# A change to a kernel

A Trainium2 kernel in raw Bass. Each change is traced through the code before it is run; then its result is given, and at the end why.

## The inputs

The reference program's inputs, by name, type and shape:

~~~text
x: float32 [4, 512, 512]
ctx_512: float32 [4, 512, 128]
L0_xattn_q_norm_w: float32 [512]
L0_xattn_k_norm_w: float32 [128]
L0_xattn_w_out: float32 [512, 512]
L0_ffn_W_router: float32 [512, 8]
L0_ffn_W_gate: float32 [512, 1376]
L0_ffn_W_up: float32 [512, 1376]
L0_ffn_W_down: float32 [1376, 512]
L0_ffn_sA_gate: float32 [512, 8]
L0_ffn_sB_gate: float32 [8, 1376]
L0_ffn_sA_up: float32 [512, 8]
L0_ffn_sB_up: float32 [8, 1376]
L0_ffn_sA_down: float32 [1376, 8]
L0_ffn_sB_down: float32 [8, 512]
L0_ffn_A_gate: float32 [8, 512, 8]
L0_ffn_B_gate: float32 [8, 8, 1376]
L0_ffn_A_up: float32 [8, 512, 8]
L0_ffn_B_up: float32 [8, 8, 1376]
L0_ffn_A_down: float32 [8, 1376, 8]
L0_ffn_B_down: float32 [8, 8, 512]
L0_ffn_expert_bias: float32 [8]
L1_xattn_W_k: float32 [128, 128]
L1_xattn_b_k: float32 [128]
L1_xattn_ln_gamma: float32 [512]
L1_xattn_ln_beta: float32 [512]
L1_ffn_router_w: float32 [64, 512]
L1_ffn_w_gate: float32 [64, 512, 192]
L1_ffn_w_up: float32 [64, 512, 192]
L1_ffn_w_down: float32 [64, 192, 512]
~~~

## The kernel

This version passes the check below. Parts that the changes do not touch are left out, as marked.

~~~python
import concourse.bass as bass
from concourse import mybir
F32 = mybir.dt.float32
F32R = mybir.dt.float32r
BF16 = mybir.dt.bfloat16
U32 = mybir.dt.uint32
ALU = mybir.AluOpType
ACT = mybir.ActivationFunctionType
AX = mybir.AxisListType.X
P = 128
B, T, C = 4, 512, 512
NT = T // P
# ... lines 13 to 27 left out
E1, K1, F1, CAP = 64, 8, 192, 128
# ... lines 29 to 31 left out
NTOK = B * T
# ... lines 33 to 36 left out
class Chain:
    def __init__(self, engine, sem, per, base=0):
        self.engine, self.sem, self.per, self.base, self.n = engine, sem, per, base, 0
    def __call__(self, instruction):
        self.n += 1
        instruction.then_inc(self.sem, 1)
        self.engine.wait_ge(self.sem, self.base + self.n)
    def post(self, instruction):
        self.n += 1
        instruction.then_inc(self.sem, 1)
        return self.n
    def need(self, n):
        self.engine.wait_ge(self.sem, self.base + n)
    def end(self):
        assert self.n == self.per, (self.sem, self.n, self.per)
def build(nc, x, ctx_in, w, out, hx, acc):
# ... lines 53 to 64 left out
    PS = nc.alloc_psum_tensor("PS", [P, 8 * 512], F32)
    def bank(i, a=0, b=512, parts=P):
        return PS[0:parts, i * 512 + a:i * 512 + b]
    projected = PS[:, 2 * 512:4 * 512].rearrange("p (t c) -> p t c", t=NT)[:, :, 0:PJ]
    ident = sb("ident", [P, P])
# ... lines 70 to 133 left out
    def prob(t, n):
        base, tile = {3: (0, P3), 2: (0, P2), 1: (0, P3), 0: (2 * T, P3)}[t]
        width = (t + 1) * P
        return tile[:, base + n * width:base + (n + 1) * width]
# ... lines 138 to 171 left out
    MK = sb("MK", [P, NT, E1])
# ... lines 173 to 199 left out
    names = ("x_loaded ctx_loaded rev_loaded f_in f_out f_dve alone_dve alone_pool alone_pe alone_sp "
             "qab_ready q_ready k_ready norm_in norm_out ctxT_ps ctxT_sb kvT_ps kv_ps kv_act kv_row "
             "stack_ready stack_T stack_sb_a s_ps s_max p_ready ring_ps ring_a ring_d pv_ps out_sb sums_inv o_ready "
             "oT_hi oT_lo oT_last_hi oT_last_lo op_ps x1_ready "
             "xn_ready xT_ps xT_hi xT_lo pj_ps sig_ready lg_ready lx_ps lx_hi lx_lo wxT_ps wxT_sb "
             "wg_hi wg_lo wd_hi wd_lo gate_ps up_ps sil_ready hid_ready hh_ready hl_ready dn_ps ha_ps "
             "ld_ready ld_hi ld_lo ffn_ps x2_ready "
             "xn3_ready xT3_ps xT3_sb o1_ps o1_sb sim_ps y_ready e_ready x3_ready "
             "xn4_ready xT4_ps xT4_sb lgt_ps lgt_max lgt_exp mk_ready mk_ps key_ready "
             "gates_ready hx_stored out_stored dve_step  g_dve g_pool list_dve").split()
    S = {n: sem(n) for n in names}
    w_loaded = [sem("w_loaded0"), sem("w_loaded1")]
    M = {n: sem("m_" + n) for n in ("idx xgt_ps xgt_sb gu_ps sil wc hm_twice hm hmt_ps hmt_sb y_ps y_sb added".split())}
    scattered = [sem("scattered_even"), sem("scattered_odd")]
    acc_zeroed, combined = sem("acc_zeroed"), sem("combined")
    tables_loaded, setup_loaded, setup_dve, setup_act, tables_made = (sem(n) for n in (
        "tables_loaded", "setup_loaded", "setup_dve", "setup_act", "tables_made"))
    CONSTANTS = [(ident, w["ident"]), (identb, w["identb"]), (mask_qk, w["mask_qk"]),
# ... lines 218 to 224 stand in the diff
        def heads(ap, a, b):
            return ap.rearrange("p (h d) -> p h d", h=nh)[:, :, a:b]
        def table(ap, a, b):
            return ap[:, t, a:b].unsqueeze(1).broadcast_to([P, nh, b - a])
        yield engine.tensor_tensor(heads(tab_c[:, t, :], 0, HD), heads(wt[:, :], 0, HD), table(c_, 0, HD), ALU.mult)
        yield engine.tensor_tensor(heads(tab_s[:, t, :], 0, ROT), heads(wt[:, :], ROT, HD), table(s_, 0, ROT), ALU.mult)
        yield engine.tensor_tensor(heads(tab_s[:, t, :], ROT, HD), heads(wt[:, :], 0, ROT), table(s_, ROT, HD), ALU.mult)
    def alone(engine, name):
        engine.sem_inc(S["alone_" + name], 1)
    def list_round(dve, n, c):
        step = Chain(dve, S["list_dve"], 6, n * 6)
        for h in range(2):
            src, dst = KEYS[h], KEYS[1 - h]
            alone(dve, "dve")
            step(dve.max(next8[:, :], src[:, :]))
            alone(dve, "dve")
            step(dve.match_replace(dst[:, :], next8[:, :], src[:, :], -1.0))
            step(dve.tensor_copy(LST[:, bass.ds(16 * c + 8 * h, 8)], next8[:, :]))
        step.end()
# ... lines 244 to 248 left out
    def turning_order(tail):
        order = []
        for g in range(G):
# ... lines 252 to 269 left out
            if tail and g == G - 1:
                order += [("xT4", 0, "a"), ("xT4", 1, "a")]
# ... lines 272 to 274 left out
            if tail and g == G - 1:
                order += [("xT4", 2, "a"), ("xT4", 3, "a")]
# ... lines 277 to 282 left out
    class Ring:
        def __init__(self, order, banks, a, ps, by_act, by_dve):
            self.order, self.banks, self.a = order, banks, a
            self.base = {"ring_ps": ps, "ring_a": by_act, "ring_d": by_dve, "o_ready": G * a}
            self.at = {unit[:-1]: i for i, unit in enumerate(order)}
        def bank(self, *unit):
            return self.banks[self.at[unit] % len(self.banks)]
        def count(self, at, by):
            return sum(unit[-1] == by for unit in self.order[:at + 1])
        def turn(self, engine, *unit):
            engine.wait_ge(S["ring_ps"], 1 + self.base["ring_ps"] + self.at[unit] + 1)
        def wait_out(self, engine, at):
            by = self.order[at][-1]
            name = {"a": "ring_a", "d": "ring_d", "o": "o_ready"}[by]
            engine.wait_ge(S[name], 1 + self.base[name] + self.count(at, by))
        def out(self, engine, *unit):
            self.wait_out(engine, self.at[unit])
# ... lines 300 to 302 left out
        def all_out(self, engine, units):
            for by, name in (("a", "ring_a"), ("d", "ring_d"), ("o", "o_ready")):
                counts = [self.count(self.at[unit], by) for unit in units if self.order[self.at[unit]][-1] == by]
                if counts:
                    engine.wait_ge(S[name], 1 + self.base[name] + max(counts))
# ... lines 308 to 310 left out
    def ring(a):
        if a == 0:
            return Ring(ALONE, (4, 5, 7), 0, 0, 0, 0)
        return Ring(BESIDE, (7, 4, 5), a, len(ALONE) - len(BESIDE) + len(BESIDE) * a,
                    *(turned_by(ALONE, by) - turned_by(BESIDE, by) + turned_by(BESIDE, by) * a for by in "ad"))
    with nc.Block() as block:
        @block.sync
        def _(sp):
# ... lines 319 to 330 left out
            sp.dma_start(bk_col[:, :], w["bk"].rearrange("(p a) -> p a", a=1)).then_inc(setup_loaded, 16)
            for dst, src, n in ((gam, w["gamma"], T), (bet, w["beta"], T), (ebias, w["ebias"], E0)):
                sp.dma_start(dst[:, :], bcast(src, n)).then_inc(setup_loaded, 16)
            sp.wait_ge(setup_dve, 1)
            sp.dma_start(hx[NTOK:ROWS, :], ZR[:, :]).then_inc(S["hx_stored"], 16)
            sp.dma_start(out[NTOK:ROWS, :], ZR[:, 0:C]).then_inc(S["out_stored"], 16)
            for t in range(ROWS // P):
                sp.dma_start(acc[t * P:(t + 1) * P, :], ZR[:, 0:C]).then_inc(acc_zeroed, 16)
            sp.wait_ge(acc_zeroed, 16 * (ROWS // P))
            alone(sp, "sp")
            def feed(b):
                last = b == B - 1
                sp.wait_ge(S["pv_ps"], 1 + G * (b + 1))
                alone(sp, "sp")
                sp.wait_ge(S["x1_ready"], 1 + NT * (b + 1))
                alone(sp, "sp")
                sp.dma_start(WRAW[0][:, :], w["ffn"][0:P, :]).then_inc(w_loaded[0], 16)
                sp.dma_start(WRAW[1][:, :], w["ffn"][P:2 * P, :]).then_inc(w_loaded[1], 16)
                if not last:
# ... lines 350 to 355 stand in the diff
                def load_w(f, slot):
                    sp.wait_ge(S["wg_hi"], 1 + b * NF + f - 1)
                    sp.wait_ge(S["wg_lo"], 1 + b * NF + f - 1)
                    sp.wait_ge(S["wd_hi"], 1 + b * NF + f - 1)
                    sp.wait_ge(S["wd_lo"], 1 + b * NF + f - 1)
                    alone(sp, "sp")
                    sp.dma_start(WRAW[slot][:, :], w["ffn"][span(f, P), :]).then_inc(w_loaded[slot], 16)
                with sp.Fori(1, NF // 2) as i:
                    load_w(2 * i, 0)
                    load_w(2 * i + 1, 1)
                load_w(NF - 1, 0)
# ... lines 367 to 378 stand in the diff
        def _(pool):
            for name in S:
                if name not in BY_DMA:
                    pool.sem_inc(S[name], 1)
            for name in M:
                pool.sem_inc(M[name], 1)
            def front_power(fb, n):
                pool.wait_ge(S["f_in"], 1 + 2 * fb + n)
                if n == 1:
                    ins = pool.tensor_tensor(finv[:, :], fvar[:, :], mhalf[:, :], ALU.pow)
                else:
                    ins = pool.tensor_tensor(fms[:, :], fvar2[:, :], mhalf[:, 0:NT], ALU.pow)
                ins.then_inc(S["f_out"], 1)
            def front_q(fb, t, qab=(QA, QB)):
                pool.wait_ge(S["qab_ready"], 1 + NT * fb + t + 1)
                if not isinstance(t, int):
                    alone(pool, "pool")
                pool.tensor_tensor(QR[:, row(t), :], qab[0].unsqueeze(1), qab[1].unsqueeze(1), ALU.add).then_inc(S["q_ready"], 1)
            gstep = Chain(pool, S["g_pool"], POOL_G)
            def stack_keys(gi, g):
                gstep.base, gstep.n = gi * POOL_G, 0
                kin = KR[:, :, cols(g, HD)].unsqueeze(2).broadcast_to([P, NT, 2, HD])
                ks = KS[:, :, :].rearrange("p t (r s d) -> p t r s d", r=2, s=2)
                alone(pool, "pool")
                gstep(pool.tensor_copy(ks[:, :, :, 0, :].bitcast(F32R), kin))
                alone(pool, "pool")
                pool.tensor_tensor(ks[:, :, :, 1, :], kin, ks[:, :, :, 0, :], ALU.subtract).then_inc(S["stack_ready"], 1)
            def stack_query(gi, g, n):
                gstep.base, gstep.n = gi * POOL_G, n + 1
# ... lines 408 to 410 left out
                alone(pool, "pool")
                pool.tensor_tensor(qs[:, :, 1, :, :], qin, qs[:, :, 0, :, :], ALU.subtract).then_inc(S["stack_ready"], 1)
            def stacks(gi, g, n0=0, n1=HPG):
# ... lines 414 to 417 left out
                if n1 == HPG:
                    gstep.end()
# ... lines 420 to 435 left out
            def normed(b, n, dst, ready):
                pool.wait_ge(S["norm_out"], 1 + 4 * b + n)
                alone(pool, "pool")
# ... lines 439 to 441 left out
            def split_output(a, g):
                pool.wait_ge(S["o_ready"], 1 + a * G + g + 1)
                alone(pool, "pool")
                pool.tensor_copy(OTH[:, row(g), :], OT[:, row(g % 2), :]).then_inc(S["oT_hi"], 1)
                pool.wait_ge(S["oT_hi"], 1 + (G - 1) * a + g + 1)
                alone(pool, "pool")
                pool.tensor_tensor(OTL[:, row(g), :], OT[:, row(g % 2), :], OTH[:, row(g), :],
                                   ALU.subtract).then_inc(S["oT_lo"], 1)
            def ffn(b):
                last = b == B - 1
# ... lines 452 to 455 left out
                def hid_split(slot):
                    alone(pool, "pool")
# ... lines 458 to 476 left out
                alone(pool, "pool")
# ... lines 478 to 482 left out
            turns = ring(0)
# ... lines 484 to 491 left out
            for b in range(B - 1):
                a, turns = b + 1, ring(b + 1)
# ... lines 494 to 514 left out
            ffn(B - 1)
            for n in (2, 3, 4):
                power(B - 1, n)
            pool.wait_ge(S["norm_out"], 1 + 4 * B)
        @block.scalar
        def _(act):
# ... lines 521 to 524 left out
            def first_group(fb):
                for item, bk in enumerate(FIRST_STACKS):
                    act.wait_ge(S["stack_T"], 1 + 5 * fb + item + 1)
                    act.activation(([KST] + QST)[item][:, :], bank(bk), ACT.Copy).then_inc(S["stack_sb_a"], 1)
# ... lines 529 to 536 left out
            def attention(a, turns, b):
# ... lines 538 to 564 left out
                for g in range(G):
# ... lines 566 to 597 left out
                    if tail and g == 3:
                        normed_T("xT4", 0)
                        normed_T("xT4", 1)
# ... lines 601 to 607 left out
                    if tail and g == 3:
                        normed_T("xT4", 2)
                        normed_T("xT4", 3)
# ... lines 611 to 621 left out
            def softmax_exp(b):
                act.wait_ge(S["lgt_max"], 1 + b + 1)
                act.activation(SC[:, :, :], SC[:, :, :], ACT.Exp).then_inc(S["lgt_exp"], 1)
            def keys_values(a):
                act.wait_ge(S["ctxT_ps"], 1 + a + 1)
                act.activation(UN[:, :], bank(0), ACT.Copy).then_inc(S["ctxT_sb"], 1)
                act.wait_ge(S["kvT_ps"], 1 + a + 1)
                act.activation(KVT[:, :], bank(0), ACT.Identity, bias=bk_col[:, 0:1]).then_inc(S["kv_act"], 1)
                act.wait_ge(S["kv_ps"], 1 + a + 1)
                act.activation(KV[:, :, :], bank(0).rearrange("p (t d) -> p t d", t=NT),
                               ACT.Copy).then_inc(S["kv_row"], 1)
            def ffn(b):
                act.wait_ge(S["op_ps"], 1 + NT * (b + 1))
                for t in range(NT):
                    act.wait_ge(S["xT_ps"], 1 + NT * b + t + 1)
                    act.activation(XTH[:, :, t * P:(t + 1) * P], bank(4 + t).rearrange("p (k q) -> p k q", k=KC),
                                   ACT.Copy).then_inc(S["xT_hi"], 1)
                N0, N1 = NF // 2 + 1, NF // 2
                def wg_hi(f, slot, loads):
# ... lines 641 to 646 stand in the diff
                    act.activation(WHI[slot][:, WD:WCOLS], WRAW[slot][:, WD:WCOLS], ACT.Copy).then_inc(S["wd_hi"], 1)
                def silu(f):
                    act.wait_ge(S["gate_ps"], 1 + b * NF + f + 1)
                    act.wait_ge(S["hid_ready"], 1 + b * NF + f)
                    act.activation(SIL[:, :], bank(0), ACT.Silu).then_inc(S["sil_ready"], 1)
                def chunk(f, slot, next_loads):
                    if next_loads is not None:
                        act.wait_ge(S["up_ps"], 1 + b * NF + f)
                        wg_hi(f + 1, 1 - slot, next_loads)
                    if not (isinstance(f, int) and f < 2):
                        act.wait_ge(S["dn_ps"], 1 + b * NF + f - 1)
                    wd_hi(slot)
                    silu(f)
                for h in range(2):
                    act.wait_ge(S["lx_ps"], 1 + 2 * b + h + 1)
                    act.activation(LXH[:, h, :], bank(6 + h, parts=LR), ACT.Copy).then_inc(S["lx_hi"], 1)
                act.wait_ge(S["wxT_ps"], 1 + b + 1)
                act.activation(WXT[:, :], bank(3, parts=LR), ACT.Copy).then_inc(S["wxT_sb"], 1)
# ... lines 665 to 675 left out
                    act.activation(XTF[:, :, t * P:(t + 1) * P], bank(t).rearrange("p (k q) -> p k q", k=KC),
                                   ACT.Copy).then_inc(S["xT3_sb"], 1)
                act.wait_ge(S["o1_ps"], 1 + 1)
                act.activation(OT1[:, :], bank(4), ACT.Copy, scale=float(C) ** -0.5).then_inc(S["o1_sb"], 1)
                for t in range(NT):
                    act.wait_ge(S["y_ready"], 1 + NT * b + t + 1)
                    act.activation(Y[:, t, :], Y[:, t, :], ACT.Exp, bias=nmx[:, t:t + 1],
                                   accum_out=ssum[:, t:t + 1]).then_inc(S["e_ready"], 1)
                for t in range(NT):
                    act.wait_ge(S["xT4_ps"], 1 + t + 1)
                    act.activation(XTF[:, :, t * P:(t + 1) * P], bank(4 + t).rearrange("p (k q) -> p k q", k=KC),
                                   ACT.Copy).then_inc(S["xT4_sb"], 1)
            first_group(0)
            attention(0, ring(0), None)
            keys_values(0)
            for b in range(B - 1):
# ... lines 692 to 698 stand in the diff
            softmax_exp(B - 1)
# ... lines 700 to 706 stand in the diff
                instruction.then_inc(S[name], 1)
                dve.wait_ge(S[name], 1 + value)
            def front_norms(fb):
                fstep.base, fstep.n = fb * KSTEPS["f_dve"], 0
                dve.wait_ge(S["ctx_loaded"], 16 * (fb + 1))
                dve.wait_ge(S["x_loaded"], 16 * (fb + 1))
                alone(dve, "dve")
                for i in range(2 * NT):
                    ins = dve.bn_stats(FST6[:, i, :], CTX[:, i, :] if i < NT else XIN[:, i - NT, :])
                    if i < 2 * NT - 1:
                        ins.then_inc(S["f_dve"], 1)
                        fstep.n += 1
                    else:
                        fstep(ins)
                for i in range(2 * NT):
                    alone(dve, "dve")
                    ins = dve.bn_aggr(FMV[:, i, :], FST6[:, i, :])
                    if i < 2 * NT - 1:
                        ins.then_inc(S["f_dve"], 1)
# ... lines 726 to 760 left out
            setup = Chain(dve, setup_dve, None)
# ... lines 762 to 783 left out
            fstep.end()
# ... lines 785 to 793 left out
            def aggregate():
                alone(dve, "dve")
# ... lines 796 to 833 left out
            def attention(a, turns, b):
# ... lines 835 to 870 left out
                gstep.base, gstep.n = a * G * DVE_G, 0
# ... lines 872 to 951 left out
            def gates(b, logits):
                step(dve.tensor_reduce(sm[2][:, :], logits, AX, ALU.max))
                sig(dve.tensor_tensor(SC[:, :, :], logits, sm[2][:, :].unsqueeze(2).broadcast_to([P, NT, E1]),
                                      ALU.subtract), "lgt_max", b + 1)
                dve.wait_ge(S["lgt_exp"], 1 + b + 1)
                step(dve.tensor_reduce(sm[2][:, :], SC[:, :, :], AX, ALU.add))
                step(dve.reciprocal(sm[3][:, :], sm[2][:, :]))
                step(dve.tensor_tensor(SC[:, :, :], SC[:, :, :], sm[3][:, :].unsqueeze(2).broadcast_to([P, NT, E1]),
                                       ALU.mult))
                alone(dve, "dve")
                for t in range(NT):
                    n = step.post(dve.max(t8[:, t, :], SC[:, t, :]))
                step.need(n)
                alone(dve, "dve")
                for t in range(NT):
                    n = step.post(dve.match_replace(SR[:, t, :], t8[:, t, :], SC[:, t, :], -1.0))
                step.need(n)
                sig(dve.tensor_scalar(MK[:, :, :], SR[:, :, :], 0.0, None, ALU.is_lt), "mk_ready", b + 1)
                step(dve.tensor_tensor(SR[:, :, :], MK[:, :, :], SC[:, :, :], ALU.mult))
                step(dve.tensor_reduce(sm[2][:, :], SR[:, :, :], AX, ALU.add))
                step(dve.tensor_scalar(sm[3][:, :], sm[2][:, :], 1e-20, None, ALU.add))
                step(dve.reciprocal(sm[2][:, :], sm[3][:, :]))
                sig(dve.tensor_tensor(HN[:, :, C:HROW], SR[:, :, :],
                                      sm[2][:, :].unsqueeze(2).broadcast_to([P, NT, E1]), ALU.mult),
                    "gates_ready", b + 1)
            def keys(b, bk):
                dve.wait_ge(S["rev_loaded"], 16 * (b + 1))
                dve.wait_ge(S["mk_ps"], 1 + b + 1)
                sig(dve.tensor_tensor(KEYS[0][:, CAP:CAP + T], bank(bk, parts=E1), revt[:, :],
                                      ALU.mult), "key_ready", b + 1)
            def after_attention(a):
                def x1(t):
                    dve.wait_ge(S["op_ps"], 1 + NT * a + t + 1)
                    dve.tensor_tensor(X[:, t, :], bank(2 + t), XIN[:, t, :], ALU.add).then_inc(S["x1_ready"], 1)
                dve.wait_ge(S["out_stored"], 16 * (a + 1))
                stats(row_x, x1, "x1_ready", NT * a)
                variances(a, 1, EPS_LN)
                normed(a, 1, XN, "xn_ready")
                dve.wait_ge(S["xn_ready"], 1 + NT * (a + 1))
            def ffn(b):
                last = b == B - 1
                for t in range(NT):
                    dve.wait_ge(S["xT_hi"], 1 + NT * b + t + 1)
                    sl = slice(t * P, (t + 1) * P)
                    sig(dve.tensor_tensor(XTL[:, :, sl], bank(4 + t).rearrange("p (k q) -> p k q", k=KC),
                                          XTH[:, :, sl], ALU.subtract), "xT_lo", NT * b + t + 1)
                def w_rest(n, slot, a, z, hi, lo):
                    dve.wait_ge(S[hi], 1 + b * NF + n + 1)
# ... lines 1000 to 1005 stand in the diff
                step(dve.reciprocal(r8[0][:, :, :], r8[1][:, :, :]))
                step(dve.tensor_tensor(r8[1][:, :, :], r8[0][:, :, :],
                                       ebias[:, :].unsqueeze(1).broadcast_to([P, NT, E0]), ALU.add))
                alone(dve, "dve")
                for t in range(NT):
                    n = step.post(dve.max(top2[:, t, :], r8[1][:, t, :]))
                step.need(n)
                step(dve.memset(top2[:, :, 2:8], ABSENT))
                alone(dve, "dve")
                for t in range(NT):
                    n = step.post(dve.match_replace(r8[2][:, t, :], top2[:, t, :], r8[1][:, t, :], ABSENT))
                step.need(n)
                step(dve.tensor_tensor(r8[3][:, :, :], r8[2][:, :, :], r8[1][:, :, :], ALU.not_equal))
                step(dve.tensor_tensor(r8[2][:, :, :], r8[3][:, :, :], r8[0][:, :, :], ALU.mult))
                step(dve.tensor_reduce(sm[2][:, :], r8[2][:, :, :], AX, ALU.add))
                step(dve.tensor_scalar(sm[3][:, :], sm[2][:, :], 1e-8, float(R0), ALU.add, ALU.mult))
# ... lines 1022 to 1024 left out
                step(dve.tensor_copy(WX[:, :, R0:LR].rearrange("p t (e r) -> p t e r", e=E0),
                                     r8[3][:, :, :].unsqueeze(3).broadcast_to([P, NT, E0, R0])))
                sig(dve.tensor_tensor(LG[:, :, :, :], projected[:, :, E0:PJ].rearrange("p t (h r) -> p t h r", h=2),
                                      WX[:, :, :].unsqueeze(2).broadcast_to([P, NT, 2, LR]), ALU.mult),
                    "lg_ready", b + 1)
                def chunk(f, slot, last=False, meanwhile=lambda: None):
                    if not last:
                        w_rest(f + 1, 1 - slot, 0, WD, "wg_hi", "wg_lo")
                    w_rest(f, slot, WD, WCOLS, "wd_hi", "wd_lo")
                    meanwhile()
                    dve.wait_ge(S["sil_ready"], 1 + b * NF + f + 1)
                    dve.wait_ge(S["up_ps"], 1 + b * NF + f + 1)
                    dve.wait_ge(S["hl_ready"], 1 + b * NF + f)
                    sig(dve.tensor_tensor(HID[:, :], SIL[:, :], bank(1), ALU.mult), "hid_ready", b * NF + f + 1)
                for h in range(2):
                    dve.wait_ge(S["lx_hi"], 1 + 2 * b + h + 1)
# ... lines 1041 to 1046 stand in the diff
                fdone = KSTEPS["f_dve"] - 3 * NT - 4
                def two_chunks(i):
                    for d in (1, 2):
                        chunk(2 * i + d, d % 2)
                        if d == 1 and isinstance(i, int) and not last:
                            front_scales(b + 1)
                        list_round(dve, (NF // 2 - 1) * 2 * b + 2 * i + d - 1, 2 * i + d - 1)
                        if d == 2 and not last:
                            fstep.base, fstep.n = (b + 1) * KSTEPS["f_dve"] + fdone + i * 3, 0
                            dve.wait_ge(S["q_ready"], 1 + NT * (b + 1) + i)
                            front_q(b + 1, i)
                two_chunks(0)
                alone(dve, "dve")
                with dve.Fori(1, NF // 2 - 1) as i:
                    two_chunks(i)
                chunk(NF - 2, 1)
                if not last:
                    fstep.base, fstep.n = (b + 1) * KSTEPS["f_dve"], fdone + 3 * NT
                    dve.wait_ge(S["q_ready"], 1 + NT * (b + 2))
                    front_k(b + 1)
                    fstep.end()
# ... lines 1068 to 1070 left out
                sig(dve.tensor_tensor(LD[:, :], bank(2, parts=LR), WXT[:, :], ALU.mult), "ld_ready", b + 1)
# ... lines 1072 to 1078 left out
            def last_tail(b):
# ... lines 1080 to 1086 left out
                        shifted[t] = shift_y(t, scaled[t])
                    if t > 0:
                        peak_y(t - 1, shifted[t - 1])
                divide_y(b, 0, NT - 1)
                for t in range(NT - 1):
                    x3(t)
                    n = stats_x3(b, t)
                divide_y(b, NT - 1, NT)
                x3(NT - 1)
                n = stats_x3(b, NT - 1)
                step.need(n)
                aggregate()
                variances(b, 4, EPS_LN)
                dve.wait_ge(S["hx_stored"], 16 * (b + 1))
                normed(b, 4, HN, "xn4_ready")
                dve.wait_ge(S["lgt_ps"], 1 + b + 1)
# ... lines 1103 to 1126 stand in the diff
                pe.matmul(dst, a[0], b_[0], start=first, stop=False, **kw)
                pe.matmul(dst, a[0], b_[1], start=False, stop=False, **kw)
                return pe.matmul(dst, a[1], b_[0], start=False, stop=last, **kw)
            def masks(at, nh, width, c):
                per = min(nh, 512 // width)
                for n in range(0, nh, per):
                    blocks = PS[:, at + n * width:at + (n + per) * width].rearrange("p (n k) -> p n k", n=per)
                    mm = pe.matmul(blocks[:, :, c:c + P], identb[:, :], mask_qk[:, :].unsqueeze(1).broadcast_to(
                        [P, per, P]), start=False, stop=True, skip_group_check=True)
                return mm
            def scores(gi, i):
                t, n0, nh, at, width = MAX_UNITS[i]
                n_keys = (t + 1) * P
                for n in range(nh):
                    a = at + n * width
                    pe.matmul(PS[:, a:a + n_keys], QST[n0 + n][:, t * P:(t + 1) * P], KST[:, 0:n_keys],
                              start=(a % 512 == 0), stop=False, skip_group_check=True)
                masks(at, nh, width, t * P).then_inc(S["s_ps"], 1)
            def first_group(fb):
                for item, bk in enumerate(FIRST_STACKS):
                    pe.wait_ge(S["stack_ready"], 1 + 5 * G * fb + item + 1)
                    if bk == 4 and fb > 0:
                        pe.wait_ge(S["x2_ready"], 1 + NT * (fb - 1) + 1)
                    for t in range(NT):
                        mm = pe.transpose(bank(bk, t * P, (t + 1) * P), ([KS] + QS)[item][:, t, :], ident[:, :])
# ... lines 1152 to 1158 left out
            def attention(a, turns, b):
# ... lines 1160 to 1166 left out
                def turn(g, t, n0, nh=1):
# ... lines 1168 to 1170 left out
                    bk = turns.bank("P", g, t, n0, nh)
                    for n in range(nh):
                        for j in range(t + 1):
                            c = (n * (t + 1) + j) * P
                            mm = pe.transpose(bank(bk, c, c + P), prob(t, n0 + n)[:, j * P:(j + 1) * P], ident[:, :])
                    mm.then_inc(S["ring_ps"], 1)
                def stack(g, item):
                    pe.wait_ge(S["stack_ready"], 1 + 5 * (a * G + g) + item + 1)
                    turns.free(pe, "stack", g, item)
                    bk = turns.bank("stack", g, item)
                    for t in range(NT):
                        mm = pe.transpose(bank(bk, t * P, (t + 1) * P), ([KS] + QS)[item][:, t, :], ident[:, :])
# ... lines 1183 to 1193 left out
                def inverse(g):
                    pe.wait_ge(S["sums_inv"], 1 + a * G + g + 1)
                    turns.free(pe, "inverse", g)
                    bk = turns.bank("inverse", g)
                    for t in range(NT):
                        mm = pe.transpose(bank(bk, t * P, (t + 1) * P), RDB[:, t * HPG:(t + 1) * HPG, :].rearrange(
                            "p n d -> p (n d)"), ident[:, :])
                    mm.then_inc(S["ring_ps"], 1)
                def normed_T(name, ready, src, t):
                    pe.wait_ge(S[ready], 1 + NT * b + t + 1)
                    turns.free(pe, name, t)
                    bk = turns.bank(name, t)
                    for k in range(KC):
                        mm = pe.transpose(bank(bk, k * P, (k + 1) * P), src[:, t, k * P:(k + 1) * P], ident[:, :])
# ... lines 1208 to 1219 left out
                def logits():
                    turns.out(pe, "xT4", NT - 1)
                    for t in range(NT):
                        for k in range(KC):
                            mm = pe.matmul(bank(1, t * E1, (t + 1) * E1), XTF[:, k, t * P:(t + 1) * P], rw[:, k, :],
                                           start=(k == 0), stop=(k == KC - 1))
                    mm.then_inc(S["lgt_ps"], 1)
                for g in range(G):
# ... lines 1228 to 1259 left out
                    if tail and g == G - 1:
                        normed_T("xT4", "xn4_ready", HN, 0)
                        normed_T("xT4", "xn4_ready", HN, 1)
                    if g < G - 1:
                        stack(g + 1, 2)
                        stack(g + 1, 3)
                    turn(g, 1, 0, 2)
                    turn(g, 1, 2, 2)
                    if tail and g == G - 1:
                        normed_T("xT4", "xn4_ready", HN, 2)
                        normed_T("xT4", "xn4_ready", HN, 3)
                    if g < G - 1:
                        stack(g + 1, 4)
                    turn(g, 0, 0, 4)
                    if g < G - 1:
                        scores_next(g + 1, 0)
                        scores_next(g + 1, 1)
# ... lines 1277 to 1284 stand in the diff
                for k0, k1 in ((0, KC - 1), (KC - 1, KC)):
                    if k1 < KC:
                        pe.wait_ge(S["oT_lo"], 1 + (G - 1) * (a + 1))
                    else:
                        pe.wait_ge(S["oT_last_lo"], 1 + a + 1)
                    for t in range(NT):
                        if k1 < KC and t == 1:
                            inverse(G - 1)
                        sl = slice(t * P, (t + 1) * P)
                        for k in range(k0, k1):
                            mm = three(bank(2 + t), (OTH[:, k, sl], OTL[:, k, sl]), (woH[:, k, :], woL[:, k, :]),
                                       k == 0, k == KC - 1)
                        if k1 == KC:
                            mm.then_inc(S["op_ps"], 1)
                    if k1 < KC:
                        pe.wait_ge(S["ctxT_sb"], 1 + a + 1)
                        pe.matmul(bank(0), wk[:, :], UN[:, :], start=True, stop=True).then_inc(S["kvT_ps"], 1)
                pe.wait_ge(S["kv_act"], 1 + a + 1)
                for t in range(NT):
# ... lines 1304 to 1314 stand in the diff
                    for k in range(KC):
                        mm = pe.transpose(bank(4 + t, k * P, (k + 1) * P), XN[:, t, k * P:(k + 1) * P], ident[:, :])
                    mm.then_inc(S["xT_ps"], 1)
                for t in range(NT):
                    pe.wait_ge(S["xT_lo"], 1 + NT * b + t + 1)
                    sl = slice(t * P, (t + 1) * P)
                    for k in range(KC):
                        mm = three(bank(2 + t // 2, (t % 2) * 256, (t % 2) * 256 + PJ),
                                   (XTH[:, k, sl], XTL[:, k, sl]), (acH[:, k, :], acL[:, k, :]), k == 0, k == KC - 1)
                    if t % 2:
                        mm.then_inc(S["pj_ps"], 1)
                def gate_up(f, slot, parts="weights lora"):
                    hi, lo = WHI[slot], WLO[slot]
                    pe.wait_ge(S["wg_lo"], 1 + b * NF + f + 1)
                    for h, (bk, free, done) in enumerate(((0, "sil_ready", "gate_ps"), (1, "hid_ready", "up_ps"))):
                        if "weights" in parts:
                            pe.wait_ge(S[free], 1 + b * NF + f)
                            for k in range(KC):
                                c0 = k * 2 * P + h * P
                                three(bank(bk), (hi[:, c0:c0 + P], lo[:, c0:c0 + P]), (XTH[:, k, :], XTL[:, k, :]),
                                      k == 0, False)
                        if "lora" in parts:
                            c0 = WBG + h * P
                            three(bank(bk), (hi[0:LR, c0:c0 + P], lo[0:LR, c0:c0 + P]), (LXH[:, h, :], LXL[:, h, :]),
                                  False, True).then_inc(S[done], 1)
                def down(f, slot):
                    hi, lo = WHI[slot], WLO[slot]
                    pe.wait_ge(S["wd_lo"], 1 + b * NF + f + 1)
                    pe.wait_ge(S["hl_ready"], 1 + b * NF + f + 1)
                    three(bank(2, parts=LR), (hi[:, WAD:WAD + LR], lo[:, WAD:WAD + LR]),
                          (HH[slot][:, :], HL[slot][:, :]), False, False, skip_group_check=True)
                    for t in range(NT):
                        sl = slice(t * P, (t + 1) * P)
                        mm = three(bank(4 + t), (HH[slot][:, sl], HL[slot][:, sl]),
# ... lines 1349 to 1355 stand in the diff
                    for t in range(NT):
                        mm = pe.transpose(bank(6 + h, t * P, (t + 1) * P, parts=LR), LG[:, t, h, :], ident[:, :])
                    mm.then_inc(S["lx_ps"], 1)
# ... lines 1359 to 1367 stand in the diff
                    for d in (1, 2):
                        gate_up(2 * i + d, d % 2)
                        down(2 * i + d - 1, (d + 1) % 2)
                slot = (NF - 1) % 2
                hi, lo = WHI[slot], WLO[slot]
                pe.wait_ge(S["wd_lo"], 1 + b * NF + NF)
                pe.wait_ge(S["hl_ready"], 1 + b * NF + NF)
                three(bank(2, parts=LR), (hi[:, WAD:WAD + LR], lo[:, WAD:WAD + LR]), (HH[slot][:, :], HL[slot][:, :]),
                      False, True, skip_group_check=True).then_inc(S["ha_ps"], 1)
                for t in range(NT):
                    sl = slice(t * P, (t + 1) * P)
                    mm = three(bank(4 + t), (HH[slot][:, sl], HL[slot][:, sl]),
                               (hi[:, WD:WD + C], lo[:, WD:WD + C]), False, False, skip_group_check=True)
                mm.then_inc(S["dn_ps"], 1)
                pe.wait_ge(S["ld_lo"], 1 + b + 1)
                for t in range(NT):
# ... lines 1384 to 1386 left out
            def last_tail(b):
                for t in range(NT):
                    pe.wait_ge(S["xn3_ready"], 1 + NT * b + t + 1)
                    for k in range(KC):
                        mm = pe.transpose(bank(t, k * P, (k + 1) * P), XN[:, t, k * P:(k + 1) * P], ident[:, :])
# ... lines 1392 to 1401 left out
                for t in range(NT):
                    pe.wait_ge(S["xn4_ready"], 1 + NT * b + t + 1)
                    for k in range(KC):
                        mm = pe.transpose(bank(4 + t, k * P, (k + 1) * P), HN[:, t, k * P:(k + 1) * P], ident[:, :])
# ... lines 1406 to 1411 left out
                mm.then_inc(S["lgt_ps"], 1)
                pe.wait_ge(S["mk_ready"], 1 + b + 1)
                alone(pe, "pe")
                for t in range(NT):
                    mm = pe.transpose(bank(5, t * P, (t + 1) * P, parts=E1), MK[:, t, :], ident[:, :])
                mm.then_inc(S["mk_ps"], 1)
            pe.wait_ge(setup_loaded, SETUP_LOADED)
            first_group(0)
            attention(0, ring(0), None)
            for b in range(B - 1):
                ffn(b)
                first_group(b + 1)
                attention(b + 1, ring(b + 1), b)
            ffn(B - 1)
            last_tail(B - 1)
# ... lines 1427 to 1453 left out
    with nc.Block() as block:
        @block.sync
        def _(sp):
# ... lines 1457 to 1460 left out
            def reload(e, s, r):
                sp.wait_ge(M["y_ps"], 1 + e + 1 - NW)
                alone(sp, "sp")
                sp.wait_ge(expert_loaded[s], 16 * r)
                alone(sp, "sp")
# ... lines 1466 to 1468 left out
        def _(pool):
            def gather(e, s):
                alone(pool, "pool")
                pool.tensor_copy(IDX1[s][:, :], IDX[:, bass.ds(e, 1)]).then_inc(M["idx"], 1)
                pool.wait_ge(M["idx"], 1 + e + 1)
                alone(pool, "pool")
# ... lines 1475 to 1477 left out
            def scatter(e, s, r):
                if not isinstance(r, int) or r > 0 or s > 1:
                    pool.wait_ge(scattered[s % 2], 16 * (r * (NX // 2) + s // 2))
                    alone(pool, "pool")
                pool.sem_inc(M["added"], 1)
                pool.wait_ge(M["y_sb"], 1 + e + 1)
                alone(pool, "pool")
# ... lines 1485 to 1498 left out
            alone(pool, "pool")
# ... lines 1500 to 1509 left out
        def _(pe):
            def rows_T(e, s, r):
                pe.wait_ge(gathered[s], 16 * (r + 1))
                pe.wait_ge(M["xgt_sb"], 1 + e - 1 if not isinstance(e, int) or e > 1 else 1)
                for k in range(KC):
                    mm = pe.transpose(bank(s % 2, k * P, (k + 1) * P), XG[s][:, k * P:(k + 1) * P], ident[:, :])
# ... lines 1516 to 1526 left out
            def hidden_T(e, s):
# ... lines 1528 to 1530 left out
                for h in range(2):
                    mm = pe.transpose(bank(4, h * P, (h + 1) * P), HM[s % 2][:, h * P:(h + 1) * P], ident[:, :])
# ... lines 1533 to 1545 left out
            pe.transpose(bank(0, 0, E1), LST[:, :], ident[0:E1, 0:E1]).then_inc(lst_ps, 1)
# ... lines 1547 to 1589 left out
        def _(dve):
            dve.tensor_copy(KEYS[0][:, 0:CAP], LST[:, :]).then_inc(lst_ready, 1)
            dve.wait_ge(lst_ready, 1)
            done = 6 * B * (NF // 2 - 1) * 2
            step = Chain(dve, S["list_dve"], 2 * CAP // 8, done)
# ... lines 1595 to 1598 left out
            step.end()
# ... lines 1600 to 1602 left out
            step = Chain(dve, S["list_dve"], 4, done + 2 * CAP // 8)
# ... lines 1604 to 1616 left out
                                         in1=bank(2 + u, F1 + P, 2 * F1), op0=ALU.mult,
                                         op1=ALU.mult).then_inc(M["hm_twice"], 1)
                dve.scalar_tensor_tensor(out=HM[u][:, 0:F1], in0=SL[u][:, :], scalar=WC[u][:, 0:1],
                                         in1=bank(2 + u, F1, 2 * F1), op0=ALU.mult,
                                         op1=ALU.mult).then_inc(M["hm"], 1)
            def hidden_T(e, u):
                dve.wait_ge(M["hmt_ps"], 1 + e + 1)
                dve.wait_ge(M["y_ps"], 1 + e - 1 if not isinstance(e, int) or e > 1 else 1)
                dve.tensor_copy(HMT[u][:, :, :], bank(4, 0, 2 * P).rearrange(
                    "p (h q) -> p h q", h=2)).then_inc(M["hmt_sb"], 1)
            dve.wait_ge(gathered[0], 16)
            gated(0, 0, 0)
            def expert(e, s, r):
                hidden_T(e - 1, (s - 1) % 2)
                dve.wait_ge(gathered[s], 16 * (r + 1))
                gated(e, s, r)
# ... lines 1633 to 1639 stand in the diff
    c = {}
    c["ident"] = np.eye(P, dtype=np.float32)
    bf = mybir.dt.np(BF16)
    c["identb"] = np.eye(P).astype(bf)
    later = p[None, :] > p[:, None]
    c["mask_qk"] = np.where(later, -1e30, 0.0).astype(bf)
    c["dummy"] = (NTOK + p).astype(np.float32)[:, None]
    c["revt"] = np.tile(2 * NTOK - np.arange(NTOK, dtype=np.float32), (E1, 1))
    inv = (np.float32(1.0) / np.float32(10000.0) ** (np.arange(0, HD, 2, dtype=np.float32) / np.float32(HD)))
    fr = np.outer(np.arange(T, dtype=np.float32), inv.astype(np.float32)).astype(np.float32)
    emb = np.concatenate([fr, fr], -1)
    cos, sin = np.cos(emb.astype(np.float64)), np.sin(emb.astype(np.float64))
    sin = sin * np.where(np.arange(HD) < ROT, -1.0, 1.0)
    tiled = lambda a: np.ascontiguousarray(a.astype(np.float32).reshape(NT, P, HD).transpose(1, 0, 2))
    scale = float(HD) ** -0.5
    c["cos_q"], c["sin_q"], c["cos_k"], c["sin_k"] = tiled(cos * scale), tiled(sin * scale), tiled(cos), tiled(sin)
    return c
def lay_out(i):
# ... lines 1658 to 1683 left out
    o["bk"], o["gamma"], o["beta"] = a["L1_xattn_b_k"], a["L1_xattn_ln_gamma"], a["L1_xattn_ln_beta"]
# ... lines 1685 to 1693 left out
def kernel(**inputs):
# ... lines 1695 to 1706 left out
    return r.results[0]["out"][0:NTOK].reshape(B, T, C)
~~~

## The check

Each version is built for the chip and then run in the instruction-level simulator with its race detector on. The run must end, and the outputs must be finite and agree with the reference within bounds. A version can fail by a data race, a semaphore race, a deadlock, NaN or inf, wrong values, a read of memory that it has not written, or a refusal by the build. The simulator fills memory that was never written with NaN and refuses most reads of bytes that still belong to an earlier tile. The race detector takes semaphore waits and drains, with what follows from them, as order. Queue order serves between TensorE's matmuls and transposes, except in the row-tile case below; on another engine it does not order a compute instruction's write after an earlier compute instruction's read, whatever the distance. It also counts as data races, when nothing orders them, two engines on one PSUM bank and 32-partition quadrant, reads included; two matmuls from different row tiles of one tiling mode into one bank and quadrant; and two Pool instructions in which different Q7 cores both read or both write the same 16 partitions, the cores being counted from each operand's start partition. A wait on an engine's compute instruction covers its earlier compute instructions. Most reads of SBUF or PSUM bytes last written under another tensor's name are refused, padding included.

## Change 1, to the kernel above

~~~diff
--- before.py
+++ after.py
@@ -218,7 +218,7 @@
                  (dummy, w["dummy"]), (wk, w["wk"]),
                  (rw, w["rw"]), (wo_raw, w["wo"]), (ac_raw, w["acat"]), (bd_raw, w["bdown"])]
     SETUP_LOADED = 16 * (len(CONSTANTS) + 4)
-    DVE_B, DVE_G, POOL_G = KSTEPS["dve"], KSTEPS["g_dve"], KSTEPS["g_pool"]
+    DVE_G, POOL_G = KSTEPS["g_dve"], KSTEPS["g_pool"]
     POOL_TABLES = 2
     def rotary_table(engine, kind, t):
         tab_c, tab_s, wt, c_, s_, nh = {"q": (cosw, sinw, wq_bc, cq, sq, H), "k": (cosk, sink, wkn_bc, ck, sk, G)}[kind]
@@ -350,6 +350,8 @@
                     sp.wait_ge(S["ctxT_ps"], 1 + b + 1)
                     alone(sp, "sp")
                     load_batch(b + 1)
+                if b > 0:
+                    store_rows(b - 1)
                 sp.wait_ge(S["key_ready"], 1 + b)
                 alone(sp, "sp")
                 sp.dma_start(revt[:, :], w["revt"][:, cols(b, T)]).then_inc(S["rev_loaded"], 16)
@@ -367,12 +369,14 @@
                 sp.wait_ge(S["x3_ready"], 1 + NT * (b + 1))
                 alone(sp, "sp")
                 sp.dma_start(rows(out[span(b, T), :], NT), X[:, :, :]).then_inc(S["out_stored"], 16)
+            def store_rows(b):
                 sp.wait_ge(S["gates_ready"], 1 + b + 1)
                 alone(sp, "sp")
                 sp.dma_start(rows(hx[span(b, T), :], NT), HN[:, :, :]).then_inc(S["hx_stored"], 16)
             for b in range(B - 1):
                 feed(b)
             feed(B - 1)
+            store_rows(B - 1)
             sp.wait_ge(S["hx_stored"], 16 * (B + 1))
             sp.wait_ge(S["out_stored"], 16 * (B + 1))
         @block.gpsimd
@@ -641,6 +645,8 @@
                     act.wait_ge(w_loaded[slot], 16 * loads)
                     act.activation(WHI[slot][:, 0:WD], WRAW[slot][:, 0:WD], ACT.Copy).then_inc(S["wg_hi"], 1)
                 wg_hi(0, 0, b * N0 + 1)
+                if b > 0:
+                    softmax_exp(b - 1)
                 act.wait_ge(S["pj_ps"], 1 + 2 * (b + 1))
                 act.activation(r8[0][:, :, :], projected[:, :, 0:E0], ACT.Exp, scale=-1.0).then_inc(S["sig_ready"], 1)
                 def wd_hi(slot):
@@ -692,7 +698,6 @@
                 ffn(b)
                 first_group(b + 1)
                 attention(b + 1, ring(b + 1), b)
-                softmax_exp(b)
                 keys_values(b + 1)
             ffn(B - 1)
             last_tail(B - 1)
@@ -700,7 +705,7 @@
             act.wait_ge(S["lgt_exp"], 1 + B)
         @block.vector
         def _(dve):
-            step = Chain(dve, S["dve_step"], DVE_B)
+            step = Chain(dve, S["dve_step"], None)
             gstep = Chain(dve, S["g_dve"], DVE_G)
             fstep = Chain(dve, S["f_dve"], KSTEPS["f_dve"])
             def sig(instruction, name, value):
@@ -1000,6 +1005,9 @@
                     sig(dve.tensor_tensor(WLO[slot][:, a:z], WRAW[slot][:, a:z], WHI[slot][:, a:z], ALU.subtract),
                         lo, b * NF + n + 1)
                 w_rest(0, 0, 0, WD, "wg_hi", "wg_lo")
+                if b > 0:
+                    dve.wait_ge(S["lgt_ps"], 1 + b)
+                    gates(b - 1, bank(1, 0, NT * E1).rearrange("p (t e) -> p t e", t=NT))
                 n = step.post(dve.memset(WX[:, :, 0:R0], 1.0 / R0))
                 dve.wait_ge(S["sig_ready"], 1 + b + 1)
                 step(dve.tensor_scalar(r8[1][:, :, :], r8[0][:, :, :], 1.0, None, ALU.add))
@@ -1041,6 +1049,8 @@
                     sig(dve.tensor_tensor(LXL[:, h, :], bank(6 + h, parts=LR), LXH[:, h, :], ALU.subtract),
                         "lx_lo", 2 * b + h + 1)
                 step(dve.tensor_copy(KEYS[0][:, 0:CAP], LST[:, :]))
+                if b > 0:
+                    keys(b - 1, 2)
                 chunk(0, 0)
                 if not last:
                     front_norms(b + 1)
@@ -1103,24 +1113,13 @@
                 gates(b, bank(4, 0, NT * E1).rearrange("p (t e) -> p t e", t=NT))
                 keys(b, 5)
             attention(0, ring(0), None)
-            step.base, step.n, step.per = 0, 0, KSTEPS["dve_first"]
             after_attention(0)
-            step.end()
-            step.per = DVE_B
             for b in range(B - 1):
-                step.base, step.n = KSTEPS["dve_first"] + b * DVE_B, 0
-                turns = ring(b + 1)
                 ffn(b)
-                attention(b + 1, turns, b)
-                dve.wait_ge(S["lgt_ps"], 1 + b + 1)
-                gates(b, bank(1, 0, NT * E1).rearrange("p (t e) -> p t e", t=NT))
+                attention(b + 1, ring(b + 1), b)
                 after_attention(b + 1)
-                keys(b, 1)
-                step.end()
-            step.base, step.n, step.per = KSTEPS["dve_first"] + (B - 1) * DVE_B, 0, KSTEPS["dve_last"]
             ffn(B - 1)
             last_tail(B - 1)
-            step.end()
         @block.tensor
         def _(pe):
             def three(dst, a, b_, first, last, **kw):
@@ -1277,8 +1276,6 @@
                     times_v(g)
                     if tail and g == 0:
                         keys_out()
-                if tail:
-                    logits()
                 for t in range(NT):
                     mm = pe.transpose(bank(0, t * P, (t + 1) * P), CTX[:, t, :], ident[:, :])
                 mm.then_inc(S["ctxT_ps"], 1)
@@ -1304,11 +1301,7 @@
                     mm = pe.transpose(bank(0, t * P, (t + 1) * P), KVT[:, t * P:(t + 1) * P], ident[:, :])
                 mm.then_inc(S["kv_ps"], 1)
                 if tail:
-                    pe.wait_ge(S["mk_ready"], 1 + b + 1)
-                    alone(pe, "pe")
-                    for t in range(NT):
-                        mm = pe.transpose(bank(1, t * P, (t + 1) * P, parts=E1), MK[:, t, :], ident[:, :])
-                    mm.then_inc(S["mk_ps"], 1)
+                    logits()
             def ffn(b):
                 for t in range(NT):
                     pe.wait_ge(S["xn_ready"], 1 + NT * b + t + 1)
@@ -1349,7 +1342,7 @@
                                    (hi[:, WD:WD + C], lo[:, WD:WD + C]), False, False, skip_group_check=True)
                     mm.then_inc(S["dn_ps"], 1)
                 pe.wait_ge(S["kv_row"], 1 + b + 1)
-                pe.wait_ge(S["key_ready"], 1 + b)
+                pe.wait_ge(S["lgt_max"], 1 + b)
                 gate_up(0, 0, "weights")
                 pe.wait_ge(S["lg_ready"], 1 + b + 1)
                 for h in range(2):
@@ -1359,9 +1352,16 @@
                 for t in range(NT):
                     mm = pe.transpose(bank(3, t * P, (t + 1) * P, parts=LR), WX[:, t, :], ident[:, :])
                 mm.then_inc(S["wxT_ps"], 1)
+                if b > 0:
+                    pe.wait_ge(S["mk_ready"], 1 + b)
+                    alone(pe, "pe")
+                    for t in range(NT):
+                        mm = pe.transpose(bank(2, t * P, (t + 1) * P, parts=E1), MK[:, t, :], ident[:, :])
+                    mm.then_inc(S["mk_ps"], 1)
                 pe.wait_ge(S["lx_lo"], 1 + 2 * (b + 1))
                 gate_up(0, 0, "lora")
-                for bk in (2, 4, 5, 6, 7):
+                pe.wait_ge(S["key_ready"], 1 + b)
+                for bk in (4, 5, 6, 7, 2):
                     pe.matmul(bank(bk), zrow[:, 0:P], zrow[:, :], start=True, stop=False, skip_group_check=True)
                 alone(pe, "pe")
                 with pe.Fori(0, NF // 2) as i:
@@ -1633,7 +1633,7 @@
             experts(dve, expert, 1, E1)
             hidden_T(E1 - 1, 1)
 BY_DMA = {"x_loaded", "ctx_loaded", "hx_stored", "out_stored", "dve_step", "g_dve", "g_pool", "list_dve", "f_dve", "rev_loaded"}
-KSTEPS = {"f_dve": 38, "dve_first": 8, "dve": 79, "dve_last": 71, "g_dve": 1, "g_pool": 5}
+KSTEPS = {"f_dve": 38, "g_dve": 1, "g_pool": 5}
 def shape_constants():
     import numpy as np
     p = np.arange(P)
~~~

### Trace

1. Hunks in order.
- Constants: `DVE_B` goes.
- SP: `store_rows(b - 1)` enters `feed(b)` for b > 0, the HN store leaves the end of `feed`, and `store_rows(B - 1)` is added. Semaphores: `gates_ready`, `hx_stored`.
- ACT: `softmax_exp(b - 1)` moves into `ffn(b)`. It works on SC with `lgt_max` and `lgt_exp`.
- DVE: `step` becomes one chain with per=None. `gates(b - 1)` on bank 1 and `keys(b - 1, 2)` on bank 2 move into `ffn(b)`.
- PE: `logits()` moves behind the kv transposes. The MK transposes move into `ffn` on bank 2. `lgt_max` replaces `key_ready` before `gate_up`, and `key_ready` now guards the zeroing, with bank 2 last.
- `KSTEPS` loses three entries.

2. Do the counts hit the right trips? The pool adds 1 to each of these semaphores first.
- In b=1, `attention(1)` has tail batch 0 and `logits` brings `lgt_ps` to 2. DVE waits `1 + b` = 2.
- `gates(0)` signals `lgt_max` with value 1, so the semaphore reads 2. `softmax_exp(0)` waits 1+0+1 = 2 and PE waits `1 + b` = 2.
- `mk_ready` reaches 2 and PE waits 2. `mk_ps` reaches 2 and `keys(0)` waits 2. `key_ready` reaches 2 and both PE and SP wait 2.
- In b=3 all of these are 4; `last_tail(3)` takes them to 5.
- In b=0 the waits are for 1, already met.
The numbers agree.

3. Does the chain on `dve_step` still count correctly? Before, the base was 8 + b*79 with n reset to 0 and an `end()` assert at each boundary, so base+n was already continuous. Now base is 0 and n runs on. `dve_step` is in `BY_DMA`, so it has no initial 1. The printed bodies under `dve.Fori` use `sig`, `fstep` and a `Chain` of their own in `list_round`, so no printed `step` call repeats at run time. On this chain `step.end()`, which compares n with per, is gone from every printed place. Closed on the printed lines.

4. Bank 1: can PE overwrite the logits before DVE has read them? DVE reads bank 1 in `tensor_reduce(sm[2]...)` and in the subtract that signals `lgt_max`; `step` completes the first read before the second. PE goes through banks 4 to 7 (xT) and banks 2 and 3 (pj), then `pe.wait_ge(S["lgt_max"], 1 + b)`, and only then does `gate_up` write banks 0 and 1. Bank 0 is guarded by `kv_row`. Before `logits`, the printed work since its old place uses bank 0, banks 2 to 5 and a ring bank out of (7, 4, 5), so bank 1 is untouched there. The bank is safe.

5. XTF stays live longer. Who writes it next? ACT writes it in the xT4 turns, and `logits` begins with `turns.out(pe, "xT4", NT - 1)`. ACT's next printed step on the x side is XTH, after `xT_ps`, which PE signals after `logits`. By the Trainium skill's tensor engine page, matmuls complete in program order, so `xT_ps` covers the reads. The allocations are left out, so an address shared with UN or KVT cannot be checked; the names are separate.

6. Bank 2: do the MK transposes collide with readers of `projected`? `projected` spans banks 2 and 3, with t=0,1 in bank 2. ACT reads it before `sig_ready` and DVE waits for that. The LG product is the last printed read and signals `lg_ready`. PE passes `lg_ready` at `1 + b + 1` before the lx transposes, hence before MK. While DVE runs `keys(b - 1, 2)` on partitions 0-63, PE writes banks 0 and 1 with the lora part, and ACT may read bank 3 for WXT. The PSUM page of the Trainium skill makes a collision a matter of bank and quadrant, and these banks differ. PE then waits for `key_ready` before `for bk in (4, 5, 6, 7, 2)`. The zero matmul has `start=True` over 128 partitions, so the bits left by the transposes are cleared and the accumulation starts from zero.

7. Can the waits form a cycle in `ffn(1)`?
- ACT finishes XTH and `wg_hi(0)`, then waits for `lgt_max`. DVE needs `xT_hi`, `wg_hi` and `lgt_ps`, none behind that wait, and signals `lgt_max`.
- ACT gives `lgt_exp`. PE passes pj without either.
- DVE finishes `gates(0)`, then needs `sig_ready`, which needs pj. It signals `lg_ready`.
- PE does lx, wxT, then MK on `mk_ready`, already given. ACT does `lx_hi`; DVE does `lx_lo` and then `keys(0)`, which needs `mk_ps`. PE issued MK before waiting for `lx_lo`.
- PE's `key_ready` follows. `keys(0)` needs `rev_loaded` 16, issued in `feed(0)`.
No cycle appears.

8. SP in `feed(1)`: it issues both first weight loads and `load_batch(2)`, then waits for `gates_ready` at 2. That needs only WRAW[0], already loading. Then `key_ready` at 2 allows revt to be reloaded, after its reader. `x3_ready` comes later. Does the next HN write wait on a store that sits behind it? Batch 1's HN needs `hx_stored` 32: the zero store plus `store_rows(0)`, issued in `feed(1)` ahead of the `x3_ready` wait. For b=3, `last_tail` waits 64: zero rows plus batches 0, 1, 2, the last stored in `feed(3)`. The final `store_rows(3)` brings 80, which is `16 * (B + 1)`. The attention wait for HN is left out; by the printed one its value is `16 * (b + 1)`. Can a later store fill an earlier wait? `store_rows(b)` follows `gates_ready`, which follows that wait, so no.

9. MK, SC, SR and HN reuse: `gates(1)` writes MK only after DVE passed `mk_ps` in `keys(0)`. SC goes DVE to ACT to DVE through `lgt_max` and `lgt_exp`. The `gates_ready` sig waits for the last SR read. sm[2] and sm[3] are chained again by `step` before the router uses them. HN columns C:HROW are written in `gates` after the earlier store's wait.

10. Does the list see the same data? `keys(b - 1, 2)` writes `KEYS[0][:, CAP:CAP+T]` after the LST copy to columns 0:CAP. The first `list_round` stands in `two_chunks(0)`, after `chunk(0, 0)`. The column ranges are disjoint, and each write is waited for. The revt slice is that of batch b-1, loaded in `feed(b - 1)`. After batch 3, `keys(3, 5)` still feeds the second block.

11. PE's removed `mk_ready` wait at the end of the tail: did it protect banks 4 to 7 for xT? `xn_ready` now comes after DVE's attention work and the x1 reads; `logits` has waited for the xT4 outs, the last tail units on ACT. The rest of the ring matches b=0, but the `free` lines are left out. No printed reader is left open.

12. The riskiest new access is the MK transpose into bank 2, closed by `lg_ready` before it and `key_ready` after it. The HN store order is next and closes as well. What remains is unseen aliasing of XTF or SC and unseen ring lines. The forecast is that the run ends with right values.

Verdict before the run: it passes the check (chance of passing: 86 in 100).

### Result

The version failed with a data race.

~~~text
PsumBankConflict: PSUM bank conflict (core 0): PE WRITE(PS) and the earlier Activation READ(PS) both use PSUM bank 4, partitions 0-31, and nothing orders them: the earlier instruction is Activation instruction #269 and engine PE is only synchronized with Activation instructions through #268.
Prior Instruction I-1833 : ACT Activation wait:S[ring_ps]>=138 out=[dt.float32@XTF_120_set+384:[[2048, 128], [512, 4], [1, 128]]] in=[dt.float32@PS_set+2048:[[4096, 128], [1, 512]], 0, 1, 0] func=ActivationFunctionType.Copy  update:S[ring_a]++1
Current Instruction I-7027 :  PE Matmult out=[dt.float32@PS_set+2048:[[4096, 128], [1, 512]]] in=[dt.float32r@woH_65_set:[[2048, 128], [1, 512]], dt.float32r@OTH_100_set+256:[[2048, 128], [1, 128]]] start_tensor_calc=True stop_tensor_calc=False tile_size=(128, 128) tile_position=(0, 0) 
~~~

## Trying a fix

The message sets a PE write at `PS_set+2048`, which is bank 4, against Activation instruction #269, which reads bank 4 into `XTF_120_set+384`: column block t = 3, the last xT4 copy. PE is synchronized only through #268. Its write uses `woH` and `OTH_100_set+256`, so it is the first matmul of `three(bank(2 + t), ...)` at t = 2, k = 0. Before the change, `logits()` stood ahead of this projection and opened with `turns.out(pe, "xT4", NT - 1)`, which waits for that copy. Taking `logits()` out of its old place removed the wait from there too; it now follows the writes to banks 2 to 5. Step 11 counts on it as already passed. A repair can wait for this copy before the projection. The old place restores PE's former order, while the logits matmuls may stay late. Only tail attentions have xT4 units, so the wait belongs under `tail`. The other moved PE waits keep a guard before their bank's next writer.

~~~diff
--- before.py
+++ after.py
@@ -1277,4 +1277,6 @@
                     if tail and g == 0:
                         keys_out()
+                if tail:
+                    turns.out(pe, "xT4", NT - 1)
                 for t in range(NT):
                     mm = pe.transpose(bank(0, t * P, (t + 1) * P), CTX[:, t, :], ident[:, :])
~~~

The wait covers Activation #269 and all earlier Activation reads before any projection write, in each of the three tail attentions. It is the wait PE had at this place before the change, so it adds no cycle, and the later one in `logits()` is then already met. No count or space changes. The remaining risk is a second race hidden behind this one: the moved `lgt_ps` and `lgt_max` waits also ordered DVE and ACT, partly against left-out lines. Chance of passing: 82 in 100.

The patched version passed the check.

The run confirms that the restored wait removes the reported race and that no second fault shows in the check; the patched version was not run on a chip. The patch cures the fault. The late logits matmuls stay late. PE gives up running the ctx transposes, which use bank 0, and the projection blocks in banks 2 and 3 beside the last xT4 copy. The wait left in `logits()` is now redundant.

## Why change 1 failed

Before the change the wait at the head of `logits()` protected bank 4 as well as XTF. Without it PE was likely ordered only through the ring: with three banks, `inverse(G - 1)` waits for the bank of xT4 2, not for that of xT4 3. The body of `free` is left out, so this is inferred; the message's #268 fits it.

The rule comes from the message, and the Trainium skill's PSUM page agrees: TensorE writing and ScalarE reading one bank and quadrant at once is a hardware collision, with an error status and mostly wrong read data. A chip is harmed whenever the two overlap; not run.

The trace in hindsight. Step 4 holds for bank 1 but stopped short. It recorded that between the old and new place of `logits()` PE uses "bank 0, banks 2 to 5 and a ring bank out of (7, 4, 5)", but asked only whether bank 1 survives. The overlap of banks 4 and 5 with the ring was on the page and was not followed.

Step 5 quoted the deciding wait at its new place and used it only for XTF. Step 11 relied on it for the banks of the next `ffn`, where it does hold, but its conclusion that no printed reader was left open is false: the last xT4 copy was an open reader of bank 4.

`Ring(BESIDE, (7, 4, 5), ...)`, `bank(2 + t)` for t = 2 and 3, and the old position of `logits()` were enough to raise the question. Step 12 therefore named the wrong riskiest access, the MK transpose into bank 2. The semaphore counts of steps 2 and 8 recount correctly, and the patched version passed with them unchanged.

To carry over. When a call that begins with a wait is moved later on a PE queue, list every PSUM bank that the instructions it passes will write, and find for each the wait that still covers the last ACT or DVE access, read or write, in the same bank and quadrant, as well as checking the moved call's own operands.
